# A change to a kernel

A Trainium2 kernel in Tile for eight cores. Each change is traced through the code before it is run; then its result is given, and at the end why.

## The inputs

From the reference program:

~~~python
kernel_name = 'mk_seq_postln_d1_jaxref_r4_e854fa'
~~~

The reference program's inputs, by name, type and shape, before any split over the cores:

~~~text
L0_attn_hidden_states: bfloat16 [2, 2048, 256]
L0_attn_Wq: bfloat16 [256, 256]
L0_attn_bq: bfloat16 [256]
L0_attn_Wk: bfloat16 [256, 256]
L0_attn_bk: bfloat16 [256]
L0_attn_Wv: bfloat16 [256, 256]
L0_attn_bv: bfloat16 [256]
L0_ffn_W_r: bfloat16 [256, 256]
L0_ffn_W_k: bfloat16 [256, 256]
L0_ffn_W_v: bfloat16 [256, 256]
L0_ffn_mu_r: bfloat16 [256]
L0_ffn_mu_k: bfloat16 [256]
~~~

## The kernel

This version passes the check below. Lines that stand in the diff are not repeated here, as marked.

~~~python
# ... lines 1 to 3 stand in the diff
import concourse.tile as tile
from concourse import mybir
BF = mybir.dt.bfloat16
F32 = mybir.dt.float32
ACT = mybir.ActivationFunctionType
ALU = mybir.AluOpType
# ... lines 10 to 16 stand in the diff
    inv = np.power(np.float32(10000.0), np.float32(-2.0) * np.arange(8, dtype=np.float32) / np.float32(16.0))
    ang = np.arange(S, dtype=np.float32)[:, None] * inv[None, :].astype(np.float32)
    cos, sin = np.repeat(np.cos(ang), 2, axis=1).T, np.repeat(np.sin(ang), 2, axis=1).T
    sgn = np.where(np.arange(16) % 2 == 0, -1.0, 1.0)[:, None]
    slot = np.concatenate([cos, sin * sgn], axis=0)
# ... lines 22 to 207 stand in the diff
            for ch in range(2):
                for dh in range(2):
                    nc.tensor.transpose(
                        ps[:, ch, dh * 128 : dh * 128 + 128], wf[n][:, dh, ch * 128 : ch * 128 + 128], ident
                    )
            t = cp.tile([128, 2, 256], BF, name=n + "T")
            nc.vector.tensor_copy(out=t[:], in_=ps[:])
            if i is None:
                wT[n] = t
                return
            cur = cp.tile([128, 2, 256], BF, name=n + "cur")
            prv = cp.tile([128, 2, 256], BF, name=n + "prv")
            muf = cp.tile([128, 2], F32, name=n + "mu")
            muc = cp.tile([128, 2], F32, name=n + "muc")
# ... lines 222 to 402 stand in the diff
~~~

## The check

Each version is built for the chip and then run in the instruction-level simulator with its race detector on. The run must end, and the outputs must be finite and agree with the reference within bounds. A version can fail by a data race, a semaphore race, a deadlock, NaN or inf, wrong values, a read of memory that it has not written, or a refusal by the build. The simulator fills memory that was never written with NaN and refuses most reads of bytes that still belong to an earlier tile. Tile gives a tile its slot at its first write; tiles of one tag take their slots in the order in which the code first writes them, while other ready work may be reordered; a deadlock over slots is found when the kernel is built.

## Change 1, to the kernel above

~~~diff
--- before.py
+++ after.py
@@ -1,3 +1,4 @@
+import contextlib
 import numpy as np
 import ml_dtypes
 import concourse.bass as bass
@@ -10,7 +11,7 @@
 GROUPS = [list(range(8))]
 S = 2048
 D = 256
-EXT = 514
+NA = 386
 def input_shard_spec():
     return {"L0_attn_hidden_states": ("core_a", None, None)}
 def _rope():
@@ -22,186 +23,193 @@
     return np.tile(slot, (4, 1)).astype(np.float32)
 def _tables():
     tab = _rope()
-    t, p = np.meshgrid(np.arange(16), np.arange(128), indexing="ij")
-    tabk = tab[:, (16 * p + t).reshape(-1)]
-    tabq = np.zeros((4, 128, EXT), np.float32)
+    tabe = np.zeros((4, 128, 2), np.float32)
     mask = np.ones((4, 2, 1), np.float32)
     for c in range(4):
-        rows = np.concatenate([np.arange(512), [127, -1]]) + 512 * c
-        tabq[c] = tab[:, rows % S]
+        tabe[c] = tab[:, np.array([512 * c + 127, (512 * c - 1) % S])]
     mask[0, 1, 0] = 0.0
     m = np.arange(128)
     ident = np.eye(128, dtype=np.float32)
     dup = ((m[:, None] // 32 == m[None, :] // 32) & (m[:, None] % 16 == m[None, :] % 16)).astype(np.float32)
-    return tabk, tabq, mask, np.concatenate([ident, dup], axis=1)
+    return tab, tabe, mask, np.concatenate([ident, dup], axis=1)
 def kernel(tc, ins, outs):
     nc = tc.nc
     x = ins["L0_attn_hidden_states"]
     out = outs[0]
     bf = ml_dtypes.bfloat16
-    tabk_np, tabq_np, mask_np, const_np = _tables()
-    tabk_d = nc.inline_tensor(tabk_np.astype(bf), name="tabk")
-    tabq_d = nc.inline_tensor(tabq_np.astype(bf), name="tabq")
+    tab_np, tabe_np, mask_np, const_np = _tables()
+    tab_d = nc.inline_tensor(tab_np.astype(bf), name="ropetab")
+    tabe_d = nc.inline_tensor(tabe_np.astype(bf), name="ropeext")
     mask_d = nc.inline_tensor(mask_np, name="maskx")
     const_d = nc.inline_tensor(const_np.astype(bf), name="constm")
-    import contextlib
+    PE, AC, DV = mybir.EngineType.PE, mybir.EngineType.Activation, mybir.EngineType.DVE
     with contextlib.ExitStack() as st:
         cp = st.enter_context(tc.sbuf_pool(name="cp", bufs=1))
-        pp = st.enter_context(tc.sbuf_pool(name="pp", bufs=4))
+        pp = st.enter_context(tc.sbuf_pool(name="pp", bufs=5))
         wk = st.enter_context(tc.sbuf_pool(name="wk", bufs=2))
         ps_sc = st.enter_context(tc.psum_pool(name="ps_sc", bufs=2))
         ps_av = st.enter_context(tc.psum_pool(name="ps_av", bufs=1))
         ps_mi = st.enter_context(tc.psum_pool(name="ps_mi", bufs=1))
-        nc.scalar.preload_act_table_set("natural_log_exp_and_others")
         pid = nc.sync.partition_id()
-        c4 = pid % 4
-        x_sb = cp.tile([128, 16, D], BF, name="x_sb")
-        xr = x[0].rearrange("(p t) d -> p t d", t=16)
+        xs = [cp.tile([128, 4, D], BF, name=f"xs{s}") for s in range(4)]
+        tab = [cp.tile([128, 512], BF, name=f"tab{s}") for s in range(4)]
         wq = cp.tile([128, 2, D], BF, name="wq")
         wkk = cp.tile([128, 2, D], BF, name="wkk")
         wv = cp.tile([128, 2, D], BF, name="wv")
         const = cp.tile([128, 256], BF, name="const")
         brow = cp.tile([1, 2, 256], BF, name="brow")
-        tabk = cp.tile([128, S], BF, name="tabk")
-        tabq = cp.tile([128, EXT], BF, name="tabq")
+        tabe = cp.tile([128, 2], BF, name="tabe")
         maskx = cp.tile([2, 1], F32, name="maskx")
-        xq = cp.tile([128, 4, D], BF, name="xq")
         xe = cp.tile([2, D], BF, name="xe")
         bvb = cp.tile([128, D], BF, name="bvb")
         mu = cp.tile([128, 2, 2], BF, name="mu")
         wf = {n: cp.tile([128, 2, D], BF, name=n) for n in ("W_r", "W_k", "W_v")}
+        offs = [nc.sync.snap(((pid + s) % 4) * 512) for s in range(4)]
+        def load_slab(s):
+            nc.sync.dma_start(
+                out=xs[s][:], in_=x[0][bass.ds(offs[s], 512), :].rearrange("(t p) d -> p t d", p=128)
+            )
+        def load_tab(s):
+            nc.sync.dma_start(out=tab[s][:], in_=tab_d[:, bass.ds(offs[s], 512)])
         nc.scalar.dma_start(out=const[:], in_=const_d[:, :])
-        nc.sync.dma_start(out=x_sb[:, 0:4, :], in_=xr[:, 0:4, :])
+        nc.scalar.dma_start(out=wq[:], in_=ins["L0_attn_Wq"].rearrange("(h p) d -> p h d", p=128))
         nc.scalar.dma_start(out=wkk[:], in_=ins["L0_attn_Wk"].rearrange("(h p) d -> p h d", p=128))
-        nc.scalar.dma_start(out=wq[:], in_=ins["L0_attn_Wq"].rearrange("(h p) d -> p h d", p=128))
-        nc.gpsimd.dma_start(out=brow[:, 0, :], in_=ins["L0_attn_bq"][None, :])
-        nc.gpsimd.dma_start(out=brow[:, 1, :], in_=ins["L0_attn_bk"][None, :])
-        nc.sync.dma_start(
-            out=xq[:], in_=x[0][bass.ds(c4 * 512, 512), :].rearrange("(t p) d -> p t d", p=128)
-        )
-        nc.sync.dma_start(out=tabq[:], in_=tabq_d[bass.ds(c4, 1), :, :].rearrange("o p f -> (o p) f"))
-        nc.scalar.dma_start(out=tabk[:, 0:512], in_=tabk_d[:, 0:512])
-        nc.sync.dma_start(out=x_sb[:, 4:8, :], in_=xr[:, 4:8, :])
-        nc.scalar.dma_start(out=tabk[:, 512:], in_=tabk_d[:, 512:])
+        nc.scalar.dma_start(out=brow[:, 0, :], in_=ins["L0_attn_bq"][None, :])
+        nc.scalar.dma_start(out=brow[:, 1, :], in_=ins["L0_attn_bk"][None, :])
+        nc.scalar.preload_act_table_set("natural_log_exp_and_others")
+        load_slab(0)
+        c4 = nc.sync.snap(pid % 4)
+        nc.sync.dma_start(out=xe[0:1, :], in_=x[0][bass.ds(offs[0] + 127, 1), :])
+        nc.sync.dma_start(out=xe[1:2, :], in_=x[0][bass.ds(offs[3] + 511, 1), :])
+        load_tab(0)
+        nc.sync.dma_start(out=tabe[:], in_=tabe_d[bass.ds(c4, 1), :, :].rearrange("o p f -> (o p) f"))
         nc.scalar.dma_start(out=wv[:], in_=ins["L0_attn_Wv"].rearrange("(h p) d -> p h d", p=128))
-        nc.sync.dma_start(out=xe[0:1, :], in_=x[0][bass.ds(c4 * 512 + 127, 1), :])
-        nc.sync.dma_start(out=xe[1:2, :], in_=x[0][bass.ds(((pid + 3) % 4) * 512 + 511, 1), :])
+        for s in range(1, 4):
+            load_slab(s)
+            load_tab(s)
         nc.sync.dma_start(out=maskx[:], in_=mask_d[bass.ds(c4, 1), :, :].rearrange("o p f -> (o p) f"))
-        nc.sync.dma_start(out=x_sb[:, 8:16, :], in_=xr[:, 8:16, :])
-        nc.gpsimd.dma_start(out=bvb[:], in_=ins["L0_attn_bv"][None, :].to_broadcast([128, D]))
-        for i, n in enumerate(("mu_r", "mu_k")):
-            nc.gpsimd.dma_start(out=mu[:, i, :], in_=ins["L0_ffn_" + n].rearrange("(h p) -> p h", p=128))
-        for n in ("W_r", "W_k", "W_v"):
-            nc.gpsimd.dma_start(out=wf[n][:], in_=ins["L0_ffn_" + n].rearrange("(h p) d -> p h d", p=128))
         ident = const[:, 0:128]
         dup = const[:, 128:256]
         one = cp.tile([1, 1], BF, name="one")
-        nc.vector.memset(one[:], 1.0)
         eps = cp.tile([128, 1], F32, name="eps")
-        nc.vector.memset(eps[:], 1e-5)
         vaug = cp.tile([128, 16, 16, 32], BF, name="vaug")
-        nc.gpsimd.memset(vaug[:], 1.0)
+        wst = {n: cp.tile([128, 2, 4, 128], BF, name="wst" + n) for n in "kq"}
+        bst = cp.tile([1, 2, 4, 128], BF, name="bst")
+        bcol = cp.tile([128, 8], F32, name="bcol")
+        xT = [cp.tile([128, 2, 512], BF, name=f"xT{s}") for s in range(4)]
+        xeT = cp.tile([128, 2, 2], BF, name="xeT")
+        KT = [[cp.tile([128, 512], BF, name=f"KT{g}{s}") for s in range(4)] for g in range(4)]
+        QTA = [cp.tile([128, NA], BF, name=f"QTA{g}") for g in range(4)]
+        QTB = cp.tile([128, 4, 128], BF, name="QTB")
+        xbv = cp.tile([128, 4, D], F32, name="xbv")
+        xbve = cp.tile([2, D], F32, name="xbve")
+        mv1 = cp.tile([128, 4, 2], F32, name="mv1")
+        rs1 = cp.tile([128, 4], F32, name="rs1")
+        mv2 = cp.tile([128, 3, 2], F32, name="mv2")
+        rs2 = cp.tile([128, 3], F32, name="rs2")
         def stack(src, dst, eng):
             eng.tensor_copy(out=dst[:, :, 0:16], in_=src)
             s2 = src.rearrange("p a (i two) -> p a i two", two=2)
             d2 = dst[:, :, 16:32].rearrange("p a (i two) -> p a i two", two=2)
             eng.tensor_copy(out=d2[:, :, :, 0], in_=s2[:, :, :, 1])
             eng.tensor_copy(out=d2[:, :, :, 1], in_=s2[:, :, :, 0])
-        wst = {}
-        for n, w, eng in (("k", wkk, nc.vector), ("q", wq, nc.gpsimd)):
-            t = cp.tile([128, 2, 4, 128], BF, name="wst" + n)
+        def stack_w(n, w, eng):
             stack(
                 w[:].rearrange("p h (a e) -> p (h a) e", e=16),
-                t[:].rearrange("p h g (a e) -> p (h g a) e", e=32),
+                wst[n][:].rearrange("p h g (a e) -> p (h g a) e", e=32),
                 eng,
             )
-            wst[n] = t
-        bst = cp.tile([1, 2, 4, 128], BF, name="bst")
-        stack(
-            brow[:].rearrange("p h (a e) -> p (h a) e", e=16),
-            bst[:].rearrange("p h g (a e) -> p (h g a) e", e=32),
-            nc.vector,
-        )
-        bps = ps_mi.tile([128, 8], F32, tag="mi", name="bps")
-        for i in range(2):
+        stack_w("k", wkk, nc.gpsimd)
+        nc.gpsimd.memset(vaug[:, 0:4, :, 16:32], 1.0)
+        nc.gpsimd.memset(vaug[:, 4:16, :, 16:32], 1.0)
+        nc.gpsimd.memset(mv1[:], 1.0)
+        nc.gpsimd.dma_start(out=bvb[:], in_=ins["L0_attn_bv"][None, :].to_broadcast([128, D]))
+        for i, n in enumerate(("mu_r", "mu_k")):
+            nc.gpsimd.dma_start(out=mu[:, i, :], in_=ins["L0_ffn_" + n].rearrange("(h p) -> p h", p=128))
+        for n in ("W_r", "W_k", "W_v"):
+            nc.gpsimd.dma_start(out=wf[n][:], in_=ins["L0_ffn_" + n].rearrange("(h p) d -> p h d", p=128))
+        for t in (1, 2, 3, 0):
+            nc.gpsimd.tensor_add(out=xbv[:, t, :], in0=xs[0][:, t, :], in1=bvb[:])
+        nc.gpsimd.tensor_add(out=xbve[:], in0=xe[:], in1=bvb[0:2, :])
+        def transpose_slab(s):
+            ps = ps_mi.tile([128, 2, 512], BF, tag="mi", name="tps")
+            for t in range(4):
+                for h in range(2):
+                    nc.tensor.transpose(
+                        ps[:, h, 128 * t : 128 * t + 128], xs[s][:, t, h * 128 : (h + 1) * 128], ident
+                    )
+            nc.vector.tensor_copy(out=xT[s][:], in_=ps[:])
+        def proj_k(g, s, pool=None, tag="mi"):
+            ps = (pool or ps_mi).tile([128, 512], F32, tag=tag, name="kps")
+            for h in range(2):
+                nc.tensor.matmul(ps[:], lhsT=wst["k"][:, h, g, :], rhs=xT[s][:, h, :], start=h == 0, stop=h == 1)
+            nc.vector.scalar_tensor_tensor(
+                out=KT[g][s][:], in0=ps[:], scalar=bcol[:, 4 + g : 5 + g], in1=tab[s][:], op0=ALU.add, op1=ALU.mult
+            )
+        qtmp = {}
+        def proj_qa1(g, pool=None, tag="mi"):
+            ps = (pool or ps_mi).tile([128, NA], F32, tag=tag, name="qps")
+            for rhs, lo, n in ((xT[0], 0, 384), (xeT, 384, 2)):
+                for h in range(2):
+                    r = rhs[:, h, 128:512] if n == 384 else rhs[:, h, :]
+                    nc.tensor.matmul(
+                        ps[:, lo : lo + n], lhsT=wst["q"][:, h, g, :], rhs=r, start=h == 0, stop=h == 1
+                    )
+            t = wk.tile([128, NA], BF, tag="qtmp", name="qtmp")
+            qtmp[g] = t
+            for lo, n, tb in ((0, 384, tab[0][:, 128:512]), (384, 2, tabe[:])):
+                nc.vector.scalar_tensor_tensor(
+                    out=t[:, lo : lo + n],
+                    in0=ps[:, lo : lo + n],
+                    scalar=bcol[:, g : g + 1],
+                    in1=tb,
+                    op0=ALU.add,
+                    op1=ALU.mult,
+                )
+        def proj_qa2(g, pool=None, tag="mi", eng=None):
+            ps = (pool or ps_mi).tile([128, NA], F32, tag=tag, name="qps2")
+            nc.tensor.matmul(ps[:], lhsT=dup, rhs=qtmp[g][:], start=True, stop=True)
+            if eng is nc.scalar:
+                nc.scalar.copy(out=QTA[g][:], in_=ps[:])
+            else:
+                nc.vector.tensor_copy(out=QTA[g][:], in_=ps[:])
+        def proj_qb1():
+            ps = ps_mi.tile([128, 4, 128], F32, tag="mi", name="qbps")
             for g in range(4):
-                nc.tensor.matmul(
-                    bps[:, 4 * i + g : 4 * i + g + 1], lhsT=bst[:, i, g, :], rhs=one[:], start=True, stop=True
-                )
-        bcol = cp.tile([128, 8], F32, name="bcol")
-        nc.vector.tensor_copy(out=bcol[:], in_=bps[:])
-        def transpose_rows(dst, srcs, eng):
-            n = sum(s.shape[0] for s in srcs)
-            pt = ps_sc.tile([128, 2, n], BF, tag="sc", name="tps")
-            for h in range(2):
-                o = 0
-                for s in srcs:
-                    r = s.shape[0]
-                    nc.tensor.transpose(pt[:, h, o : o + r], s[:, h * 128 : (h + 1) * 128], ident[:r, :r])
-                    o += r
-            if eng is nc.scalar:
-                eng.copy(out=dst, in_=pt[:])
-            else:
-                eng.tensor_copy(out=dst, in_=pt[:])
-        xT = cp.tile([128, 2, S], BF, name="xT")
-        xqT = cp.tile([128, 2, EXT], BF, name="xqT")
-        transpose_rows(xT[:, :, 0:512], [x_sb[:, t, :] for t in range(4)], nc.vector)
-        transpose_rows(xqT[:, :, 0:512], [xq[:, t, :] for t in range(4)], nc.scalar)
-        transpose_rows(xqT[:, :, 512:514], [xe[:]], nc.vector)
-        for q in range(1, 4):
-            transpose_rows(
-                xT[:, :, 512 * q : 512 * q + 512],
-                [x_sb[:, t, :] for t in range(4 * q, 4 * q + 4)],
-                nc.scalar if q == 2 else nc.vector,
-            )
-        KT = [cp.tile([128, S], BF, name=f"KT{g}") for g in range(4)]
-        QT = [cp.tile([128, EXT], BF, name=f"QT{g}") for g in range(4)]
-        def proj_k(g, ch, pool, tag):
-            ps = pool.tile([128, 512], F32, tag=tag, name="kps")
-            for h in range(2):
-                nc.tensor.matmul(
-                    ps[:], lhsT=wst["k"][:, h, g, :], rhs=xT[:, h, ch * 512 : ch * 512 + 512], start=h == 0, stop=h == 1
-                )
-            nc.vector.scalar_tensor_tensor(
-                out=KT[g][:, ch * 512 : ch * 512 + 512],
-                in0=ps[:],
-                scalar=bcol[:, 4 + g : 5 + g],
-                in1=tabk[:, ch * 512 : ch * 512 + 512],
-                op0=ALU.add,
-                op1=ALU.mult,
-            )
-        def proj_q(g, lo, n, pool, tag):
-            ps = pool.tile([128, n], F32, tag=tag, name="qps")
-            for h in range(2):
-                nc.tensor.matmul(
-                    ps[:], lhsT=wst["q"][:, h, g, :], rhs=xqT[:, h, lo : lo + n], start=h == 0, stop=h == 1
-                )
-            tmp = wk.tile([128, n], BF, tag="qtmp", name="qtmp")
-            nc.vector.scalar_tensor_tensor(
-                out=tmp[:], in0=ps[:], scalar=bcol[:, g : g + 1], in1=tabq[:, lo : lo + n], op0=ALU.add, op1=ALU.mult
-            )
-            ps2 = pool.tile([128, n], F32, tag=tag, name="qps2")
-            nc.tensor.matmul(ps2[:], lhsT=dup, rhs=tmp[:], start=True, stop=True)
-            nc.vector.tensor_copy(out=QT[g][:, lo : lo + n], in_=ps2[:])
-        def proj_v(t2, pool, tag):
-            ps = pool.tile([128, 2, 256], F32, tag=tag, name="vps")
-            for i in range(2):
-                t = 2 * t2 + i
                 for h in range(2):
                     nc.tensor.matmul(
-                        ps[:, i, :], lhsT=xT[:, h, t * 128 : t * 128 + 128], rhs=wv[:, h, :], start=h == 0, stop=h == 1
+                        ps[:, g, :], lhsT=wst["q"][:, h, g, :], rhs=xT[0][:, h, 0:128], start=h == 0, stop=h == 1
+                    )
+            t = wk.tile([128, 4, 128], BF, tag="qbtmp", name="qbtmp", bufs=1)
+            qtmp["B"] = t
+            for g in range(4):
+                nc.vector.scalar_tensor_tensor(
+                    out=t[:, g, :],
+                    in0=ps[:, g, :],
+                    scalar=bcol[:, g : g + 1],
+                    in1=tab[0][:, 0:128],
+                    op0=ALU.add,
+                    op1=ALU.mult,
+                )
+        def proj_qb2():
+            ps = ps_mi.tile([128, 512], F32, tag="mi", name="qbps2")
+            nc.tensor.matmul(ps[:], lhsT=dup, rhs=qtmp["B"][:].rearrange("p g n -> p (g n)"), start=True, stop=True)
+            nc.vector.tensor_copy(out=QTB[:].rearrange("p g n -> p (g n)"), in_=ps[:])
+        def proj_v(t2):
+            ps = ps_mi.tile([128, 2, 256], F32, tag="mi", name="vps")
+            for i in range(2):
+                s, t = divmod(2 * t2 + i, 4)
+                for h in range(2):
+                    nc.tensor.matmul(
+                        ps[:, i, :],
+                        lhsT=xT[s][:, h, t * 128 : t * 128 + 128],
+                        rhs=wv[:, h, :],
+                        start=h == 0,
+                        stop=h == 1,
                     )
             nc.vector.tensor_copy(
                 out=vaug[:, 2 * t2 : 2 * t2 + 2, :, 0:16], in_=ps[:].rearrange("p i (a e) -> p i a e", e=16)
             )
-        proj_q(0, 128, 386, ps_sc, "sc")
-        proj_k(0, 0, ps_sc, "sc")
-        for ch in range(1, 4):
-            proj_k(0, ch, ps_mi, "mi")
-            proj_v(2 * ch - 2, ps_mi, "mi")
-            proj_v(2 * ch - 1, ps_mi, "mi")
-        proj_v(6, ps_mi, "mi")
-        proj_v(7, ps_mi, "mi")
         wT = {}
         def ffn_weights(n, i):
             ps = ps_mi.tile([128, 2, 256], BF, tag="mi", name="wps")
@@ -222,181 +230,300 @@
             nc.gpsimd.tensor_copy(out=muf[:], in_=mu[:, i, :])
             nc.gpsimd.tensor_scalar(out=muc[:], in0=mu[:, i, :], scalar1=-1.0, scalar2=1.0, op0=ALU.mult, op1=ALU.add)
             for ch in range(2):
-                nc.gpsimd.tensor_scalar(
-                    out=cur[:, ch, :], in0=t[:, ch, :], scalar1=muf[:, ch : ch + 1], scalar2=None, op0=ALU.mult
-                )
-                nc.gpsimd.tensor_scalar(
-                    out=prv[:, ch, :], in0=t[:, ch, :], scalar1=muc[:, ch : ch + 1], scalar2=None, op0=ALU.mult
-                )
+                for o, m in ((cur, muf), (prv, muc)):
+                    nc.gpsimd.tensor_scalar(
+                        out=o[:, ch, :], in0=t[:, ch, :], scalar1=m[:, ch : ch + 1], scalar2=None, op0=ALU.mult
+                    )
             wT[n] = (cur, prv)
         ctxT = {}
-        def attention(blk, lo, n, feed):
-            per_bank = 512 // n
-            banks = []
-            for g in range(4):
-                for k0 in range(0, 16, per_bank):
-                    for h in range(4):
-                        banks.append([(g, k, h) for k in range(k0, min(16, k0 + per_bank))])
-            av = {}
-            fed = 0
-            ngrp = (len(banks) + 2) // 3
-            for i in range(0, len(banks), 3):
-                grp = banks[i : i + 3]
-                nb = len(grp)
-                w = len(grp[0]) * n
-                sc = ps_sc.tile([128, 3, 512], F32, tag="sc", name="sc")
-                for b, units in enumerate(grp):
-                    for u, (g, k, h) in enumerate(units):
-                        nc.tensor.matmul(
-                            sc[:, b, u * n : u * n + n],
-                            lhsT=KT[g][32 * h : 32 * h + 32, k * 128 : k * 128 + 128],
-                            rhs=QT[g][32 * h : 32 * h + 32, lo : lo + n],
-                            start=True,
-                            stop=True,
-                        )
-                pt = pp.tile([128, 3, w], BF, tag="pt", name="pt")
-                nc.scalar.activation(out=pt[:, 0:nb, :], in_=sc[:, 0:nb, 0:w], func=ACT.Exp, scale=0.25)
-                for b, units in enumerate(grp):
-                    for u, (g, k, h) in enumerate(units):
-                        if g not in av:
-                            av[g] = ps_av.tile([128, n], F32, tag="av", name="av")
-                        nc.tensor.matmul(
-                            av[g][32 * h : 32 * h + 32, :],
-                            lhsT=vaug[:, k, 4 * g + h, :],
-                            rhs=pt[:, b, u * n : u * n + n],
-                            start=k == 0,
-                            stop=k == 15,
-                        )
-                        if k == 15 and h == 3:
-                            t = wk.tile([128, n], BF, tag=f"ctxT{blk}{g}", name=f"ctxT{blk}{g}", bufs=1)
-                            nc.vector.tensor_copy(out=t[:], in_=av[g][:])
-                            ctxT[blk, g] = t
-                want = len(feed) * (i // 3 + 1) // ngrp
-                while fed < want:
-                    feed[fed]()
-                    fed += 1
-        xbv = cp.tile([128, 4, D], F32, name="xbv")
-        xbve = cp.tile([2, D], F32, name="xbve")
-        for t in range(4):
-            nc.gpsimd.tensor_add(out=xbv[:, t, :], in0=xq[:, t, :], in1=bvb[:])
-        nc.gpsimd.tensor_add(out=xbve[:], in0=xe[:], in1=bvb[0:2, :])
-        def layernorm(dst, src, r):
-            stt = wk.tile([128, 6], F32, tag="bn", name="bn")
-            mv = wk.tile([128, 2], F32, tag="mv", name="mv")
-            nc.vector.bn_stats(out=stt[:r, :], in_=src)
-            nc.vector.bn_aggr(out=mv[:r, :], in_=stt[:r, :])
-            rs = wk.tile([128, 1], F32, tag="rs", name="rs")
-            nc.scalar.activation(out=rs[:r, :], in_=mv[:r, 1:2], func=ACT.Ln, bias=eps[:r, :])
-            nc.scalar.activation(out=rs[:r, :], in_=rs[:r, :], func=ACT.Exp, scale=-0.5)
-            nc.vector.tensor_scalar(
-                out=dst, in0=src, scalar1=mv[:r, 0:1], scalar2=rs[:r, :], op0=ALU.subtract, op1=ALU.mult
-            )
-        def post_attn(blk, lo, r, resid):
+        hh = {}
+        x1s = {}
+        x1T = {"A": cp.tile([128, 2, 385], BF, name="x1TA"), "B": cp.tile([128, 2, 129], BF, name="x1TB")}
+        def rstd(dst, var):
+            nc.scalar.activation(out=dst, in_=var, func=ACT.Ln, bias=eps[: dst.shape[0], :])
+            nc.scalar.activation(out=dst, in_=dst, func=ACT.Exp, scale=-0.5)
+        def pa(lo, r, idx, resid):
             ps = ps_mi.tile([128, 4, 128], BF, tag="mi", name="cps")
             for g in range(4):
-                nc.tensor.transpose(ps[:r, g, :], ctxT[blk, g][:, lo : lo + r], ident)
+                nc.tensor.transpose(ps[:r, g, :], ctxT["A", g][:, lo : lo + r], ident)
             v = ps[:r].rearrange("p g (a e) -> p (g a) e", e=32)
             rd = wk.tile([128, 16], F32, tag="rd", name="rd")
             nc.vector.reciprocal(out=rd[:r, :], in_=v[:, :, 16])
-            hh = wk.tile([128, 16, 16], F32, tag="hh", name="hh")
+            t = wk.tile([128, 16, 16], F32, tag=f"hh{idx}", name=f"hh{idx}", bufs=1)
+            hh[idx] = t
             nc.vector.tensor_tensor(
-                out=hh[:r], in0=v[:, :, 0:16], in1=rd[:r, :].unsqueeze(2).to_broadcast([r, 16, 16]), op=ALU.mult
-            )
-            h2 = hh[:r].rearrange("p a e -> p (a e)")
+                out=t[:r], in0=v[:, :, 0:16], in1=rd[:r, :].unsqueeze(2).to_broadcast([r, 16, 16]), op=ALU.mult
+            )
+            h2 = t[:r].rearrange("p a e -> p (a e)")
             nc.vector.tensor_tensor(out=h2, in0=h2, in1=resid, op=ALU.add)
-            x1 = wk.tile([128, D], BF, tag="x1", name="x1", bufs=3)
-            layernorm(x1[:r, :], h2, r)
+            bn = wk.tile([128, 6], F32, tag="bn", name="bn")
+            nc.vector.bn_stats(out=bn[:r, :], in_=h2)
+            nc.vector.bn_aggr(out=mv1[:r, idx, :], in_=bn[:r, :])
+        def norm1(idx, r):
+            x1 = wk.tile([128, D], BF, tag=f"x1{idx}", name=f"x1{idx}", bufs=1)
+            x1s[idx] = x1
+            nc.vector.tensor_scalar(
+                out=x1[:r, :],
+                in0=hh[idx][:r].rearrange("p a e -> p (a e)"),
+                scalar1=mv1[:r, idx, 0:1],
+                scalar2=rs1[:r, idx : idx + 1],
+                op0=ALU.subtract,
+                op1=ALU.mult,
+            )
             return x1
-        x1T = {"A": cp.tile([128, 2, 385], BF, name="x1TA"), "B": cp.tile([128, 2, 129], BF, name="x1TB")}
-        def ext_rows():
-            x1 = post_attn("A", 384, 2, xbve[:])
-            nc.vector.tensor_scalar(
-                out=x1[0:2, :], in0=x1[0:2, :], scalar1=maskx[:], scalar2=None, op0=ALU.mult
-            )
+        def px_ext():
+            x1 = norm1(3, 2)
+            nc.vector.tensor_scalar(out=x1[0:2, :], in0=x1[0:2, :], scalar1=maskx[:], scalar2=None, op0=ALU.mult)
             ps = ps_mi.tile([128, 2, 2], BF, tag="mi", name="xps")
             for h in range(2):
                 nc.tensor.transpose(ps[:, h, :], x1[0:2, h * 128 : h * 128 + 128], ident[0:2, 0:2])
             nc.vector.tensor_copy(out=x1T["A"][:, :, 0:1], in_=ps[:, :, 0:1])
             nc.vector.tensor_copy(out=x1T["B"][:, :, 0:1], in_=ps[:, :, 1:2])
-        x1s = {}
-        def rows1(blk, j, t):
-            x1 = post_attn(blk, 128 * j, 128, xbv[:, t, :])
-            x1s[t] = x1
+        def px(j):
+            x1 = norm1(j, 128)
             ps = ps_mi.tile([128, 2, 128], BF, tag="mi", name="xps")
             for h in range(2):
                 nc.tensor.transpose(ps[:, h, :], x1[:, h * 128 : h * 128 + 128], ident)
-            nc.vector.tensor_copy(out=x1T[blk][:, :, 1 + 128 * j : 129 + 128 * j], in_=ps[:])
-        def rows2(blk, j, t, dst):
+            nc.vector.tensor_copy(out=x1T["A"][:, :, 1 + 128 * j : 129 + 128 * j], in_=ps[:])
+        def mixed(blk, j, n):
             xt = x1T[blk]
-            cur = [xt[:, h, 1 + 128 * j : 129 + 128 * j] for h in range(2)]
-            prv = [xt[:, h, 128 * j : 128 * j + 128] for h in range(2)]
-            ps = ps_mi.tile([128, 2, 256], F32, tag="mi", name="rkps")
-            for dh in range(2):
-                ops = [(wT["W_k"][0], cur, h) for h in range(2)] + [(wT["W_k"][1], prv, h) for h in range(2)]
-                for i, (w, a, h) in enumerate(ops):
-                    nc.tensor.matmul(
-                        ps[:, 1, dh * 128 : dh * 128 + 128],
-                        lhsT=w[:, h, dh * 128 : dh * 128 + 128],
-                        rhs=a[h],
-                        start=i == 0,
-                        stop=i == 3,
-                    )
-            ops = [(wT["W_r"][0], cur, h) for h in range(2)] + [(wT["W_r"][1], prv, h) for h in range(2)]
-            for i, (w, a, h) in enumerate(ops):
-                nc.tensor.matmul(ps[:, 0, :], lhsT=a[h], rhs=w[:, h, :], start=i == 0, stop=i == 3)
-            kr = wk.tile([128, 2, 128], BF, tag="kr", name="kr")
-            nc.vector.tensor_scalar(
-                out=kr[:].rearrange("p a b -> p (a b)"), in0=ps[:, 1, :], scalar1=0.0, scalar2=None, op0=ALU.max
-            )
-            ka = wk.tile([128, 2, 128], BF, tag="ka", name="ka")
-            nc.vector.tensor_tensor(out=ka[:], in0=kr[:], in1=kr[:], op=ALU.mult)
+            return [(wT[n][0], h, xt[:, h, 1 + 128 * j : 129 + 128 * j]) for h in range(2)] + [
+                (wT[n][1], h, xt[:, h, 128 * j : 128 * j + 128]) for h in range(2)
+            ]
+        rps, es, kas, ys = {}, {}, {}, {}
+        def r_mm(blk, j, pool=None, tag="mi"):
+            ps = (pool or ps_mi).tile([128, 256], F32, tag=tag, name="rps")
+            for i, (w, h, a) in enumerate(mixed(blk, j, "W_r")):
+                nc.tensor.matmul(ps[:], lhsT=a, rhs=w[:, h, :], start=i == 0, stop=i == 3)
+            rps[blk, j] = ps
+        def r_exp(blk, j):
             e = wk.tile([128, D], F32, tag="e", name="e")
-            nc.scalar.activation(out=e[:], in_=ps[:, 0, :], func=ACT.Exp, scale=-1.0)
+            nc.scalar.activation(out=e[:], in_=rps[blk, j][:], func=ACT.Exp, scale=-1.0)
+            es[blk, j] = e
+        def r_rec(blk, j):
+            e = es[blk, j]
             nc.vector.tensor_scalar(out=e[:], in0=e[:], scalar1=1e30, scalar2=1.0, op0=ALU.min, op1=ALU.add)
             nc.vector.reciprocal(out=e[:], in_=e[:])
-            vp = ps_mi.tile([128, 256], F32, tag="mi", name="vp")
+        def k_mm(blk, j, pool=None, tag="mi", eng=None):
+            ps = (pool or ps_mi).tile([128, 2, 128], F32, tag=tag, name="kps2")
+            for dh in range(2):
+                for i, (w, h, a) in enumerate(mixed(blk, j, "W_k")):
+                    nc.tensor.matmul(
+                        ps[:, dh, :], lhsT=w[:, h, dh * 128 : dh * 128 + 128], rhs=a, start=i == 0, stop=i == 3
+                    )
+            kr = wk.tile([128, 2, 128], BF, tag="kr", name="kr")
+            ka = wk.tile([128, 2, 128], BF, tag="ka", name="ka")
+            if eng is nc.scalar:
+                nc.scalar.activation(out=kr[:], in_=ps[:], func=ACT.Relu)
+                nc.scalar.activation(out=ka[:], in_=kr[:], func=ACT.Square)
+            else:
+                nc.vector.tensor_scalar(out=kr[:], in0=ps[:], scalar1=0.0, scalar2=None, op0=ALU.max)
+                nc.vector.tensor_tensor(out=ka[:], in0=kr[:], in1=kr[:], op=ALU.mult)
+            kas[blk, j] = ka
+        def v_mm(blk, j, x1, mv):
+            ps = ps_mi.tile([128, 256], F32, tag="mi", name="vps2")
             for h in range(2):
-                nc.tensor.matmul(vp[:], lhsT=ka[:, h, :], rhs=wT["W_v"][:, h, :], start=h == 0, stop=h == 1)
-            y = wk.tile([128, D], F32, tag="y", name="y")
-            nc.vector.tensor_tensor(out=y[:], in0=vp[:], in1=e[:], op=ALU.mult)
-            nc.vector.tensor_tensor(out=y[:], in0=y[:], in1=x1s[t][:], op=ALU.add)
-            layernorm(dst, y[:], 128)
+                nc.tensor.matmul(ps[:], lhsT=kas[blk, j][:, h, :], rhs=wT["W_v"][:, h, :], start=h == 0, stop=h == 1)
+            y = wk.tile([128, D], F32, tag=f"y{blk}{j}", name=f"y{blk}{j}", bufs=1)
+            ys[blk, j] = y
+            nc.vector.tensor_tensor(out=y[:], in0=ps[:], in1=es[blk, j][:], op=ALU.mult)
+            nc.vector.tensor_tensor(out=y[:], in0=y[:], in1=x1[:], op=ALU.add)
+            bn = wk.tile([128, 6], F32, tag="bn", name="bn")
+            nc.vector.bn_stats(out=bn[:], in_=y[:])
+            nc.vector.bn_aggr(out=mv, in_=bn[:])
+        def final_norm(dst, y, mv, rs):
+            nc.vector.tensor_scalar(out=dst, in0=y[:], scalar1=mv, scalar2=rs, op0=ALU.subtract, op1=ALU.mult)
         yA = cp.tile([128, 3, D], BF, name="yA")
         yB = cp.tile([128, D], BF, name="yB")
-        eA = cp.tile([128, 8, 3 * D], BF, name="eA")
+        eA = cp.tile([128, 8, 3, D], BF, name="eA")
         eB = cp.tile([128, 8, D], BF, name="eB")
         def gather(src, dst):
-            with tc.collective(replica_groups=GROUPS, shared_outs=[dst[:]], sems=1) as cc:
+            with tc.collective(replica_groups=GROUPS, shared_outs=[dst], sems=1) as cc:
                 (recv,) = cc.sems
-                inc = cc.remote_dma_broadcast_einops(dst[:], src, remote_sem=recv, repeat="R p f -> S p R f")
-                cc.wait_inc(recv, inc, acquire=[dst[:]])
+                inc = cc.remote_dma_broadcast_einops(dst, src, remote_sem=recv, repeat="R p f -> S p R f")
+                cc.wait_inc(recv, inc, acquire=[dst])
         ov = out.rearrange("b (c t p) d -> p (b c) t d", c=4, t=4, p=128)
-        def store(src, t0, nt):
-            s = src[:].rearrange("p r (t d) -> p r t d", d=D)
-            for r in range(8):
-                (nc.sync if r % 2 == 0 else nc.gpsimd).dma_start(out=ov[:, r, t0 : t0 + nt, :], in_=s[:, r, :, :])
-        feedA = []
-        feedA += [lambda: proj_q(1, 128, 386, ps_mi, "mi")]
-        for ch in range(4):
-            feedA.append(lambda ch=ch: proj_k(1, ch, ps_mi, "mi"))
-        feedA += [lambda: proj_q(2, 128, 386, ps_mi, "mi")]
-        for ch in range(4):
-            feedA.append(lambda ch=ch: proj_k(2, ch, ps_mi, "mi"))
-        feedA += [lambda: proj_q(3, 128, 386, ps_mi, "mi")]
-        for ch in range(4):
-            feedA.append(lambda ch=ch: proj_k(3, ch, ps_mi, "mi"))
-        for g in range(4):
-            feedA.append(lambda g=g: proj_q(g, 0, 128, ps_mi, "mi"))
-        feedA += [lambda: ffn_weights("W_r", 0), lambda: ffn_weights("W_k", 1), lambda: ffn_weights("W_v", None)]
-        attention("A", 128, 386, feedA)
-        feedB = [ext_rows]
+        groups = []
+        for blk, n in (("A", NA), ("B", 128)):
+            per = 512 // n
+            banks = [
+                [(blk, g, k, h) for k in range(k0, k0 + per)]
+                for g in range(4)
+                for k0 in range(0, 16, per)
+                for h in range(4)
+            ]
+            for i in range(0, len(banks), 3):
+                groups.append((blk, n, banks[i : i + 3]))
+        n_a = sum(1 for g in groups if g[0] == "A")
+        scs, pts, av = {}, {}, {}
+        def scores(i):
+            blk, n, banks = groups[i]
+            sc = ps_sc.tile([128, 3, 512], F32, tag="sc", name="sc")
+            scs[i] = sc
+            for u in range(len(banks[0])):
+                for b, units in enumerate(banks):
+                    _, g, k, h = units[u]
+                    p = slice(32 * h, 32 * h + 32)
+                    s, t = divmod(k, 4)
+                    nc.tensor.matmul(
+                        sc[:, b, u * n : u * n + n],
+                        lhsT=KT[g][s][p, t * 128 : t * 128 + 128],
+                        rhs=QTA[g][p, :] if blk == "A" else QTB[p, g, :],
+                        start=True,
+                        stop=True,
+                    )
+        def expo(i):
+            blk, n, banks = groups[i]
+            w = len(banks[0]) * n
+            pt = pp.tile([128, 3, w], BF, tag="pt", name="pt")
+            pts[i] = pt
+            nb = len(banks)
+            nc.scalar.activation(out=pt[:, 0:nb, :], in_=scs[i][:, 0:nb, 0:w], func=ACT.Exp, scale=0.25)
+        pend = []
+        def av_burst(i, flush=False):
+            if i is not None:
+                blk, n, banks = groups[i]
+                for u in range(len(banks[0])):
+                    for b, units in enumerate(banks):
+                        pend.append((units[u], i, b, u, n))
+            if not pend:
+                return
+            cur = pend[0][0][:2]
+            while pend and pend[0][0][:2] == cur:
+                (blk, g, k, h), gi, b, u, n = pend.pop(0)
+                if (blk, g) not in av:
+                    av[blk, g] = ps_av.tile([128, n], F32, tag="av", name="av")
+                nc.tensor.matmul(
+                    av[blk, g][32 * h : 32 * h + 32, :],
+                    lhsT=vaug[:, k, 4 * g + h, :],
+                    rhs=pts[gi][:, b, u * n : u * n + n],
+                    start=k == 0,
+                    stop=k == 15,
+                )
+                if k == 15 and h == 3:
+                    t = cp.tile([128, n], BF, name=f"ctxT{blk}{g}")
+                    nc.vector.tensor_copy(out=t[:], in_=av[blk, g][:])
+                    ctxT[blk, g] = t
+        feed, pre = {}, {}
+        def at(slot, fn, before=False):
+            (pre if before else feed).setdefault(slot, []).append(fn)
+        early = [lambda: proj_v(0), lambda: proj_v(1)]
+        for s in range(1, 4):
+            early += [
+                lambda s=s: transpose_slab(s),
+                lambda s=s: proj_k(0, s),
+                lambda s=s: proj_v(2 * s),
+                lambda s=s: proj_v(2 * s + 1),
+            ]
+        for i, f in enumerate(early):
+            at(i, f)
+        later = []
+        for g in range(1, 4):
+            later += [lambda g=g: proj_qa1(g), lambda g=g: proj_qa2(g)]
+            later += [lambda g=g, s=s: proj_k(g, s) for s in range(4)]
+        later += [proj_qb1, proj_qb2]
+        later += [lambda: ffn_weights("W_r", 0), lambda: ffn_weights("W_k", 1), lambda: ffn_weights("W_v", None)]
+        for i, f in enumerate(later):
+            at(15 + 2 * i, f)
+        B0 = n_a
+        at(B0 + 2, lambda: pa(384, 2, 3, xbve[:]))
         for j in range(3):
-            feedB.append(lambda j=j: rows1("A", j, j + 1))
-            feedB.append(lambda j=j: rows2("A", j, j + 1, yA[:, j, :]))
-        feedB.append(lambda: gather(yA[:].rearrange("p t d -> p (t d)"), eA))
-        feedB.append(lambda: store(eA, 1, 3))
-        attention("B", 0, 128, feedB + [lambda: None] * 4)
-        rows1("B", 0, 0)
-        rows2("B", 0, 0, yB[:])
-        gather(yB[:], eB)
-        store(eB, 0, 1)
+            at(B0 + 3 + j, lambda j=j: pa(128 * j, 128, j, xbv[:, j + 1, :]))
+        at(B0 + 7, lambda: rstd(rs1[:], mv1[:, :, 1]), before=True)
+        at(B0 + 7, px_ext)
+        for j in range(3):
+            at(B0 + 7 + j, lambda j=j: px(j))
+            s = B0 + 10 + 3 * j
+            at(s, lambda j=j: r_mm("A", j))
+            at(s + 1, lambda j=j: r_exp("A", j), before=True)
+            at(s + 1, lambda j=j: k_mm("A", j))
+            at(s + 1, lambda j=j: r_rec("A", j))
+            at(s + 2, lambda j=j: v_mm("A", j, x1s[j], mv2[:, j, :]))
+        def finish_a():
+            rstd(rs2[:], mv2[:, :, 1])
+            for j in range(3):
+                final_norm(yA[:, j, :], ys["A", j], mv2[:, j, 0:1], rs2[:, j : j + 1])
+            gather(yA[:].rearrange("p t d -> p (t d)"), eA[:].rearrange("p r t d -> p r (t d)"))
+            for t in range(3):
+                nc.sync.dma_start(out=ov[:, :, t + 1, :], in_=eA[:, :, t, :])
+        at(B0 + 20, finish_a, before=True)
+        with tc.manual_schedule(engines={PE, AC, DV}):
+            nc.vector.memset(one[:], 1.0)
+            nc.vector.memset(eps[:], 1e-5)
+            stack_w("q", wq, nc.vector)
+            stack(
+                brow[:].rearrange("p h (a e) -> p (h a) e", e=16),
+                bst[:].rearrange("p h g (a e) -> p (h g a) e", e=32),
+                nc.vector,
+            )
+            bps = ps_av.tile([128, 8], F32, tag="av", name="bps")
+            for i in range(2):
+                for g in range(4):
+                    nc.tensor.matmul(
+                        bps[:, 4 * i + g : 4 * i + g + 1], lhsT=bst[:, i, g, :], rhs=one[:], start=True, stop=True
+                    )
+            nc.vector.tensor_copy(out=bcol[:], in_=bps[:])
+            tp = ps_sc.tile([128, 3, 1024], BF, tag="sc", name="tp0")
+            tv = tp[:, 0:1, :].rearrange("p o (h n) -> p (o h) n", h=2)
+            for t in range(4):
+                for h in range(2):
+                    nc.tensor.transpose(
+                        tv[:, h, 128 * t : 128 * t + 128], xs[0][:, t, h * 128 : (h + 1) * 128], ident
+                    )
+            nc.vector.tensor_copy(out=xT[0][:, 0, :], in_=tv[:, 0, :])
+            nc.scalar.copy(out=xT[0][:, 1, :], in_=tv[:, 1, :])
+            for h in range(2):
+                nc.tensor.transpose(tp[:, 1, 2 * h : 2 * h + 2], xe[:, h * 128 : (h + 1) * 128], ident[0:2, 0:2])
+            nc.vector.tensor_copy(out=xeT[:].rearrange("p h n -> p (h n)"), in_=tp[:, 1, 0:4])
+            proj_qa1(0, ps_sc, "sc")
+            proj_k(0, 0)
+            proj_qa2(0, ps_sc, "sc", nc.scalar)
+            scores(0)
+            for i in range(len(groups)):
+                for f in pre.get(i, ()):
+                    f()
+                expo(i)
+                if i + 1 < len(groups):
+                    scores(i + 1)
+                if i >= 1:
+                    av_burst(i - 1)
+                for f in feed.get(i, ()):
+                    f()
+            av_burst(len(groups) - 1)
+            while pend:
+                av_burst(None)
+            ps = ps_mi.tile([128, 4, 128], BF, tag="mi", name="cpsB")
+            for g in range(4):
+                nc.tensor.transpose(ps[:, g, :], ctxT["B", g][:], ident)
+            v = ps[:].rearrange("p g (a e) -> p (g a) e", e=32)
+            rd = wk.tile([128, 16], F32, tag="rd", name="rd")
+            nc.vector.reciprocal(out=rd[:], in_=v[:, :, 16])
+            hb = cp.tile([128, 16, 16], F32, name="hb")
+            nc.vector.tensor_tensor(
+                out=hb[:], in0=v[:, :, 0:16], in1=rd[:].unsqueeze(2).to_broadcast([128, 16, 16]), op=ALU.mult
+            )
+            h2 = hb[:].rearrange("p a e -> p (a e)")
+            nc.vector.tensor_tensor(out=h2, in0=h2, in1=xbv[:, 0, :], op=ALU.add)
+            bn = wk.tile([128, 6], F32, tag="bn", name="bn")
+            mvb = cp.tile([128, 2], F32, name="mvb")
+            rsb = cp.tile([128, 1], F32, name="rsb")
+            nc.vector.bn_stats(out=bn[:], in_=h2)
+            nc.vector.bn_aggr(out=mvb[:], in_=bn[:])
+            rstd(rsb[:], mvb[:, 1:2])
+            x1b = cp.tile([128, D], BF, name="x1b")
+            final_norm(x1b[:], h2, mvb[:, 0:1], rsb[:])
+            ps = ps_mi.tile([128, 2, 128], BF, tag="mi", name="xpsB")
+            for h in range(2):
+                nc.tensor.transpose(ps[:, h, :], x1b[:, h * 128 : h * 128 + 128], ident)
+            nc.vector.tensor_copy(out=x1T["B"][:, :, 1:129], in_=ps[:])
+            r_mm("B", 0, ps_sc, "sc")
+            r_exp("B", 0)
+            k_mm("B", 0, ps_sc, "sc", nc.scalar)
+            r_rec("B", 0)
+            mvc = cp.tile([128, 2], F32, name="mvc")
+            rsc = cp.tile([128, 1], F32, name="rsc")
+            v_mm("B", 0, x1b, mvc[:])
+            rstd(rsc[:], mvc[:, 1:2])
+            final_norm(yB[:], ys["B", 0], mvc[:, 0:1], rsc[:])
+        gather(yB[:], eB[:])
+        nc.sync.dma_start(out=ov[:, :, 0, :], in_=eB[:])
~~~

### Trace

1. Hunk by hunk.
 - Import and constants: `contextlib` moves to the top; `EXT = 514` becomes `NA = 386`.
 - Tables: `tab` is [128,2048] in natural row order; `tabe` holds two columns per core.
 - Loads: slabs `xs[s]` and `tab[s]` are rotated by `offs[s]`; `pp` grows to 5 buffers.
 - Tiles: `vaug`, `wst`, `bst`, `xT`, `KT`, `QTA`, `QTB`, `mv1`, `rs1`, `mv2`, `rs2` are allocated early.
 - Projections: they use tag `mi` (one bank) or `sc`; `bps` moves to tag `av`.
 - FFN weights: the gpsimd scaling becomes a loop.
 - Attention: `scores`, `expo`, `av_burst` with a list `pend`; slots in `feed` and `pre`.
 - Post-attention: it is split into `pa`, `px`, `r_mm`, `k_mm`, `v_mm`, `finish_a`.
 - Main body: all of it stands under `tc.manual_schedule(engines={PE, AC, DV})`; two gathers and the stores follow the results.

2. PSUM space. `ps_sc` has 2 slots of [128,3,512] F32, 6 KiB or 3 banks each, so 6 banks. `ps_av` and `ps_mi` have one bank each. The sum is 8, the number of banks the Trainium skill gives on its PSUM page. `tp0` is 3·1024·2 = 6 KiB and fits an `sc` slot. `tv` lies in its first bank and `tp[:, 1, ...]` in its second.

3. Key order across slabs. Slab s holds rows starting at ((pid+s)%4)·512, and K, V and the rope table all use the same s and t. The softmax sum does not depend on key order, so the rotation is harmless. `xe` rows are offs[0]+127 and offs[3]+511, which match `tabe`'s columns 512c+127 and 512c−1 modulo 2048.

4. Unwritten bytes. `vaug` columns 16:32 come from the two memsets and columns 0:16 from `proj_v`. `mv1[:, 3, :]` is written only on 2 rows by `pa(384, 2, 3, ...)`, while `rstd(rs1[:], mv1[:, :, 1])` reads 128; `nc.gpsimd.memset(mv1[:], 1.0)` supplies the others.

5. Do projections precede their uses? Block A: per = 512//386 = 1, 4·16·4 = 256 banks, 86 groups, so `n_a` = 86. `early` fills slots 0 to 13. Key k=4 of g=0 is bank 16, group 5, whose scores are emitted in iteration 4; `proj_k(0, 1)` stands in slot 3. k=8 is bank 32, group 10, emitted at 9, against slot 7. k=12 is bank 48, group 16, emitted at 15, against slot 11. For g=1, bank 64 lies in group 21, emitted at 20; `proj_k(1, 0)` is in slot 19. `later` has 23 entries and ends at slot 59, before block B. Every source is emitted earlier.

6. `mi` with one slot: `r_mm` at slot s leaves `rps` live until `r_exp` in `pre` of s+1, and `k_mm` takes the bank after that. With s = 96, 99 and 102, and no other feed function in slot s, no `mi` tile comes between. No cycle arises here.

7. `av` with one slot, in block A. `cur = pend[0][0][:2]` selects a (blk, g), and the loop pops while the head matches. Group 21 holds bank 63 (g0, k15, h3) and banks 64, 65 (g1). Each bank has one unit, so `pend` is [g0, g1, g1]. The burst pops the g0 unit, which satisfies `if k == 15 and h == 3`, and the copy to `ctxTA0` is emitted. The two g1 units stay for the next burst, after the copy. The old tile is therefore finished before the new one is first written.

8. The same question for block B. Here n = 128 and per = 4, so a bank holds four keys of one head, and each g has 4·4 = 16 banks. Groups take three banks: group 5 of block B holds banks 15, 16 and 17. Bank 15 is (g0, keys 12 to 15, h3), bank 16 is (g1, keys 0 to 3, h0), bank 17 is (g1, keys 0 to 3, h1). This is global group 86+5 = 91.

9. How does `pend` look after that group? The lines are `for u in range(len(banks[0])):` outside and `for b, units in enumerate(banks):` inside. The appended order is g0 k12 h3; g1 k0 h0; g1 k0 h1; g0 k13 h3; g1 k1 h0; g1 k1 h1; g0 k14 h3; g1, g1; g0 k15 h3; g1, g1. Nothing sorts the list, and the block A argument needed one unit per bank, which is false here.

10. Run the bursts.
 - Iteration 92 calls `av_burst(91)`. Nothing is left over, as groups 86 to 90 are all (B,0). `cur` is (B,0); one unit, k12 h3, is popped, and the loop stops at the g1 unit.
 - Iteration 93 calls `av_burst(92)`, which appends the units of banks 18 to 20, all g1. The head is (B,1), so `av[blk, g] = ps_av.tile([128, n], F32, tag="av", name="av")` makes a new tile, and the matmul for k0 h0 is its first write.
 - The k13 unit of (B,0) comes only in iteration 94's burst, and k15 h3, with the copy `nc.vector.tensor_copy(out=t[:], in_=av[blk, g][:])`, later still.

11. What does the first write of `av["B", 1]` need? `ps_av` has `bufs=1`, so it needs the slot held by `av["B", 0]`. That tile's release depends on all its accessors, which include the matmuls k13, k14 and k15 of h3 and the copy to `ctxTB0`. Those matmuls are TensorE instructions after the waiting one.

12. Could the scheduler move them ahead? The body is under `tc.manual_schedule(engines={PE, AC, DV})`, which names TensorE, so its written order is the order followed. TensorE's first g1 matmul waits for the slot; the slot waits for g0 matmuls behind it on the same engine. The Trainium skill's TensorE page has the queue pull only LDWEIGHTS ahead, with MATMULs in program order, so the hardware offers no way out either. This is a closed cycle of slot waits.

13. Is it repeated? Bank 32 falls in group 10 (banks 30 to 32) and bank 48 starts group 16 exactly, so a mixed group also stands at the second boundary. In addition, each burst after 92 removes only one run, so old `pt` tiles stay live while `expo` asks for more of the five slots, a second pressure of the same kind.

14. Remaining places, briefly. SBUF use is moderate (`eA` 12 KiB, `vaug` and `KT` 16 KiB each, `pt` 15 KiB), with a sum far below 208 KiB. `start` flags in shared banks (`proj_qb1`, `proj_qa1`) clear bits of groups already complete, so sums survive. In block B each head's first matmul writes its own 32-partition quadrant, a separate zero region. GpSimd operands are all in SBUF.

15. Weighing. The fault found is the interleaved `pend` order at block B's g0/g1 boundary with one `av` slot. It follows from constants and from the fixed TensorE order, so it holds on every schedule of this code, and it should show while the kernel is built, before any value exists. The forecast is a deadlock over the `av` slot. The residual doubt is whether `manual_schedule` allows TensorE to depart from written order.

Verdict before the run: it deadlocks (chance of passing: 6 in 100).

### Result

The version deadlocked.

~~~text
concourse.bass_interp.DeadlockException: Deadlock detected!
Tile av_1525 (needed by I-1526, InstMatmult from kernel.py::396) is waiting for a slot of tag 'av' (without tag= or offset=, a tile's tag is its name) of pool 'ps_av' (bufs=1); all of that tag's slots are held by av_1319.
If the tiles on a line above must be live at the same time, raise bufs= for their tag or give some of them another tag.
Core 0, ins I-1527, InstMatmult from kernel.py::396 deadlocked waiting for instruction I-1526, InstMatmult from kernel.py::396 to start in instruction I-1527
Core 0, ins I-1532, InstMatmult from kernel.py::279 deadlocked waiting for instruction I-1527, InstMatmult from kernel.py::396 to start in instruction I-1532
Core 0, ins I-1533, InstMatmult from kernel.py::279 deadlocked waiting for instruction I-1532, InstMatmult from kernel.py::279 to start in instruction I-1533
Core 0, ins I-1534, InstTensorCopy from kernel.py::280 deadlocked waiting for instruction I-1533, InstMatmult from kernel.py::279 to complete in instruction I-1534
Core 0, ins I-1534, InstTensorCopy from kernel.py::280 deadlocked waiting for instruction I-1532, InstMatmult from kernel.py::279 to complete in instruction I-1534
Core 0, ins I-1535, InstTensorCopy from kernel.py::281 deadlocked waiting for instruction I-1533, InstMatmult from kernel.py::279 to complete in instruction I-1535
Core 0, ins I-1535, InstTensorCopy from kernel.py::281 deadlocked waiting for instruction I-1532, InstMatmult from kernel.py::279 to complete in instruction I-1535
Core 0, ins I-1535, InstTensorCopy from kernel.py::281 deadlocked waiting for instruction I-1534, InstTensorCopy from kernel.py::280 to start in instruction I-1535
Core 0, ins I-1537, InstTensorScalarPtr from kernel.py::265 deadlocked waiting for instruction I-1535, InstTensorCopy from kernel.py::281 to start in instruction I-1537
Core 0, ins I-1539, InstMatmult from kernel.py::286 deadlocked waiting for instruction 
~~~

## Trying a fix

Step 11 found this fault. Line 396 is the `av_burst` matmul: av_1525 is `av["B", 1]`, needed by I-1526, and av_1319 is `av["B", 0]`, holding the `ps_av` slot. Lines 279 to 286 merely queue behind. The repair appends bank by bank, finishing each g first.

~~~diff
--- before.py
+++ after.py
@@ -384,6 +384,6 @@
             if i is not None:
                 blk, n, banks = groups[i]
-                for u in range(len(banks[0])):
-                    for b, units in enumerate(banks):
+                for b, units in enumerate(banks):
+                    for u in range(len(units)):
                         pend.append((units[u], i, b, u, n))
             if not pend:
~~~

Group 91 now queues four g0 units, then eight g1 units. One burst drains g0 and emits its copy; the next takes all g1 units, so at most three `pt` tiles of five stay live. Each head keeps k ascending, and k15 h3 stays last of its g. PSUM and SBUF totals are unchanged. The remaining risk is a fault hidden behind the deadlock, in the reordered tail, `finish_a` or the gathers; none shows in the printed lines. Chance of passing: 86 in 100.

The patched version passed the check.

The run confirms that bank-by-bank order breaks the slot cycle and uncovers no second fault, though the patched version was not run on a chip. The patch cures the fault for the check by reordering `pend` and adds no wait. It gives up alternating neighbouring banks in the AV matmuls of block B. `scores` keeps that alternation and needs no mending, since all the matmuls of a group write one `sc` tile, so their order cannot open a tile that waits for another.

## Why change 1 failed

The rule: with `bufs=1`, a tile of tag `av` can be first written only after the last matmul and the copy of the tile before it. The slot count comes from the pool. The TensorE order comes from `manual_schedule`, and the order of the units comes from `pend`. Before the change, `attention` walked each bank's units together, so every g was finished and copied before the next one opened its tile.

On a chip. The build stops while the instructions are being ordered, so no program exists and nothing reaches a chip.

The trace in hindsight. Steps 8 to 11 decided it and hold: group 91 mixes g0 and g1, `av_burst(91)` pops one unit, and the next burst opens the second tile.

Step 12 rested on a reading of `manual_schedule` as a fixed TensorE order. The message settles that doubt: later TensorE instructions wait for earlier ones to start.

Step 13's second pressure, `pt` tiles kept live by the one-run bursts, is not what the message reports. A second `av` slot would have left it in place. The patched version lacks it, since the burst at the boundary clears the g0 units and the following burst all of the waiting g1 units. The mixed group at bank 32 remains and is put in order by the same loops.

To carry over. When a rewrite queues accumulation work across groups into a one-slot PSUM tag, list the queue's order at a group that straddles two accumulators, for every bank width used. One unit per bank can be safe where four per bank interleave the two.
